# A change to a kernel

A Trainium2 kernel in raw Bass. Each change is traced through the code before it is run; then its result is given, and at the end why.

## The inputs

From the reference program:

~~~python
kernel_name = 'mk_adaln_ffn_d1_seqx_r4_4a0a41'
~~~

The reference program's inputs, by name, type and shape:

~~~text
x: float32 [2, 1024, 256]
cond_1024: float32 [2, 256]
L0_cond_Wx: float32 [256, 256]
L0_cond_Wh: float32 [256, 256]
L0_cond_b: float32 [256]
L0_ffn_gate_w: float32 [8, 256]
L0_ffn_wg: float32 [8, 1024, 256]
L0_ffn_wu: float32 [8, 1024, 256]
L0_ffn_wd: float32 [8, 256, 1024]
~~~

## The kernel

This version passes the check below. Parts that the changes do not touch are left out, as marked.

~~~python
from contextlib import ExitStack
import concourse.bass as bass
from concourse import mybir
F32 = mybir.dt.float32
F16 = mybir.dt.float16
I32 = mybir.dt.int32
ALU = mybir.AluOpType
ACT = mybir.ActivationFunctionType
AX = mybir.AxisListType
P = 128
SCALE = 16.0
NEG = -3.0e38
PAD = 8
ROWS_AT = (4, 5, 6, 9)
ROWS_TURN_AT = (2, 3)
ENTRY_AT = (1, 33)
TILE_AT = (4, 34)
G_AT, U_AT = (0, 6), (3, 9)
SILU_AT, MUL_AT = (3, 4, 9, 10), (6, 7, 12, 13)
TURN_AT = (12, 13, 18, 19)
HI_AT, LO_AT = (14, 15, 20, 21), (16, 17, 22, 23)
DOWN_AT = (20, 21, 22, 23, 25, 26, 27, 28)
SHIFT_AT, Y_AT = 14, 29
TURN_X_AT, X_OUT_AT = (58, 19), ((59, 60), (20, 21))
TAKE_AT = (58, 19)
XW_AT = ((25, 27, 29, 31, 55, 57), (24, 26, 30, 32, 54, 56))
BURST_AT = (60, 61, 62, 63)
UPDATE_AT = (26, 27, 28, 29, 30, 31, 32, 33, 34, 35, 36, 37, 39, 40, 41, 42, 43, 45, 47, 50, 51, 52)
FIRST = 4
def build(nc, xT, x, h0T, wx, wh, bias, gateT, w_all, tok0, out):
    B, T, D = x.shape
    H = wh.shape[0]
    E = gateT.shape[2]
    KC = H // P
    TOK = B * T
    STEPS = P // B
    NBLK = T // STEPS
    PAIRS = NBLK // 2
    WIN = 2 * STEPS
    WCOL = w_all.shape[2]
    INNER = WCOL // (3 * KC)
    HALF = INNER // 2
    IC = INNER // P
    HC = IC // 2
    QC = IC // 4 * P
    GU = KC * 2 * INNER
    CHUNK = 512
    NCH = E * WCOL // CHUNK
    RING = 4
    REGION = TOK + P
    ROW = 2 * H
    ROWP = H + PAD
    WINDOW = 2 * E
    FQ = 2 * (NBLK - FIRST)
    LEAST = FQ + 4
    QMAX = FQ + 2 * TOK // P + E - 1
    NQ = QMAX + 2 * WINDOW
    RT = 21
    UP = len(UPDATE_AT)
    UP_FROM = 2
    assert KC == 2 and B == 2 and HALF == 512 and 2 * NCH <= 3 * STEPS and FIRST % 2 == 0
    rows_dram = nc.dram_tensor("expert_rows", (E * REGION + WINDOW * P, ROWP), F32, kind="Internal").ap()
    w_cols = w_all.rearrange("p e c -> p (e c)")
    with ExitStack() as ctx:
        def sb(name, shape, dt):
            return ctx.enter_context(nc.sbuf_tensor(name, shape, dt))
        def ps(name, shape, dt):
            return ctx.enter_context(nc.psum_tensor(name, shape, dt))
        def sem(name):
            return ctx.enter_context(nc.semaphore(name))
        w_hi = sb("w_hi", [P, E, WCOL], F16)
        w_lo = sb("w_lo", [P, E, WCOL], F16)
        w_hi_cols = w_hi[:].rearrange("p e c -> p (e c)")
        w_lo_cols = w_lo[:].rearrange("p e c -> p (e c)")
        ident32 = sb("ident32", [P, P], F32)
        ident16 = sb("ident16", [P, P], F16)
        tri = sb("tri", [P, P], F16)
        all1 = sb("all1", [P, P], F16)
        wx_sb = sb("wx_sb", [P, 2, H], F32)
        wh_hi = sb("wh_hi", [P, 2, H], F16)
        wh_lo = sb("wh_lo", [P, 2, H], F16)
        wh_hi_cols = wh_hi[:].rearrange("p k n -> p (k n)")
        b_sb = sb("b_sb", [1, H], F32)
        ones = sb("ones", [1, STEPS], F32)
        h0 = sb("h0", [P, 2, B], F32)
        hi = sb("hi", [P, 2, 2, P], F16)
        lo = sb("lo", [P, 2, 2, P], F16)
        xt = sb("xt", [P, 2, 2, P], F32)
        gate_hi = sb("gate_hi", [P, 2, E], F16)
        gate_lo = sb("gate_lo", [P, 2, E], F16)
        rev = sb("rev", [P, E], F32)
        base = sb("base", [P, E], F32)
        seen = sb("seen", [P, 2, E], F16)
        lg = sb("lg", [P, E], F32)
        lg2 = sb("lg2", [P, E], F32)
        pick = sb("pick", [P, E], F32)
        oh1 = sb("oh1", [P, E], F32)
        oh2 = sb("oh2", [P, E], F32)
        chosen = sb("chosen", [P, E], F16)
        rank = sb("rank", [P, E], F32)
        st = sb("st", [P, 8], F32)
# ... lines 102 to 118 left out
        xrow = sb("xrow", [P, ROWP], F32)
        xrow16 = xrow[:, 0:H].bitcast(F16)
        xrow_meta = xrow[:, H:H + 2]
        x_T = sb("x_T", [P, 2 * KC, P], F16)
        meta_in = sb("meta_in", [P, 2], F32)
        place_now = sb("place_now", [P, 1], I32)
        weight_now = sb("weight_now", [P, 1], F32)
        y_sb = sb("y_sb", [P, H], F32)
        arena = sb("arena", [P, 2 * INNER], F32)
        hid = arena[:, 0:INNER]
        hT_hi = arena[:, INNER:INNER + INNER // 2].bitcast(F16)
        hT_lo = arena[:, INNER + INNER // 2:2 * INNER].bitcast(F16)
        stage = arena[:].rearrange("p (a c) -> p a c", a=RING)
        wh_sb = stage[:, 0, :].rearrange("p (k n) -> p k n", k=2)
        gate_sb = stage[:, 1, 0:2 * E].rearrange("p (k e) -> p k e", k=2)
        bank = [ps(f"bank{n}", [P, 512], F32) for n in range(8)]
        xw = bank[0:2]
        h32 = bank[2]
        p_y = bank[6]
        misc = bank[7]
        p_x = misc[:, 0:ROW // 2].bitcast(F16)
        p_rows = p_x
        p_lg = misc[:, 0:E]
        p_rank = misc[:, 256:256 + E]
        p_cnt = misc[:, 320:320 + E]
        BETWEEN = dict(g=(bank[3], bank[3]), u=(bank[4], bank[4]), h=(bank[5], bank[5]))
        AFTER = dict(g=(bank[3], bank[0]), u=(bank[4], bank[1]), h=(bank[5], bank[2]))
        s_w = sem("weights_in")
        s_x = [sem("x_in0"), sem("x_in1")]
        s_st = [sem(f"stage_in{n}") for n in range(RING)]
        s_c = sem("consts_vector")
        s_cp = sem("consts_pool")
        s_padc = sem("pad_made")
        s_prep = sem("weights_split")
        s_xw = sem("xw_done")
        s_clr = sem("xw_cleared")
        s_pre = sem("preact")
        s_hi = sem("h_hi")
        s_h32 = sem("h_full")
        s_lo = sem("h_lo")
        s_lg = sem("logits")
        s_tr = sem("rows_turned")
# ... lines 161 to 187 left out
        def preact(i, t):
            c = i * P + (t // 2) * 4
            return xw[t % 2][:, c:c + 4]
        def is0(v):
            return isinstance(v, int) and v == 0
        def entry(eng, which, q):
            a = queue[0:1, which, q:q + 1] if isinstance(q, int) else queue[0:1, which, bass.ds(q, 1)]
            if which == 0:
                return nc.s_assert_within(eng.value_load(a), 0, E - 1, skip_runtime_bounds_check_because=(
                    "the queue's experts are counts of comparisons, and held at E - 1 when they are written"))
            return eng.value_load(a, min_val=0, max_val=E * REGION + (WINDOW - 1) * P)
        def tiles_left(eng):
            return eng.value_load(left, min_val=0, max_val=QMAX - LEAST)
        def split_of(blk, tt):
            n = blk * STEPS + tt - 4 if isinstance(blk, int) else -1
            return n if 0 <= n < 2 * NCH else None
        def half_stage(n):
            return stage[:, n // 2 % RING, (n % 2) * CHUNK // 2:(n % 2 + 1) * CHUNK // 2]
        def modes(pr, i):
            blk = pr * 2 + i if isinstance(pr, int) else None
            return dict(routes=blk != 0, tiles=blk is None or blk >= FIRST, ahead=blk is None or blk >= FIRST - 1,
                        last=blk == NBLK - 1)
        def tiles_last(eng):
            eng.wait_ge(s_up, UP * (NBLK - UP_FROM + 1))
            return tiles_left(eng)
        @block.sync
        def _(sp):
            sp.dma_start(wh_sb, wh.rearrange("(k p) n -> p k n", p=P)).then_inc(s_w, 16)
            sp.dma_start(wx_sb[:], wx.rearrange("(k p) n -> p k n", p=P)).then_inc(s_w, 16)
            sp.dma_start(b_sb[:], bias).then_inc(s_w, 16)
            sp.dma_start(h0[:], h0T).then_inc(s_w, 16)
            sp.dma_start(gate_sb, gateT).then_inc(s_w, 16)
            sp.dma_start(tok[:], tok0).then_inc(s_w, 16)
            for i in range(2):
                sp.dma_start(xt[:, i], xT[:, :, i * P:(i + 1) * P]).then_inc(s_x[i], 16)
            def load_x(blk, i):
                sp.wait_ge(s_xw, blk + 1)
                sp.dma_start(xt[:, i], xT[:, :, bass.ds((blk + 2) * P, P)]).then_inc(s_x[i], 16)
            def load_tile(q):
                if not is0(q):
                    sp.wait_ge(s_xtp, q)
                    sp.wait_ge(s_mt, 3 * q - 2)
                row = entry(sp, 1, q)
                sp.dma_start(xrow[:], rows_dram[bass.ds(row, P), :]).then_inc(s_xrow, 16)
            def load_tile_a(blk):
                sp.wait_ge(s_up, UP * (blk - UP_FROM + 1))
                sp.wait_ge(s_sc, 32 * blk)
                load_tile(2 * (blk + 1 - FIRST))
            sp.wait_ge(s_prep, 6)
            for c in range(NCH):
                if c >= RING:
                    sp.wait_ge(s_cl, 2 * (c - RING + 1))
                sp.dma_start(stage[:, c % RING], w_cols[:, c * CHUNK:(c + 1) * CHUNK]).then_inc(s_st[c % RING], 16)
                if c in (16, 48, 80):
                    load_x((c - 16) // 32, (c - 16) // 32 % 2)
            sp.dma_start(out[0:TOK, :], x.rearrange("b t d -> (b t) d")).then_inc(s_acc, 16)
            sp.wait_ge(s_padc, 3)
            sp.dma_start(out[TOK:TOK + P, :], pad[:, 0:H]).then_inc(s_acc, 16)
            for n in range(WINDOW):
                a = E * REGION + n * P
                sp.dma_start(rows_dram[a:a + P, :], pad[:]).then_inc(s_acc, 16)
            sp.wait_ge(s_acc, 16 * (2 + WINDOW))
            load_x(3, 1)
            load_tile_a(3)
            for blk in range(FIRST, NBLK - 2):
                load_tile(2 * (blk - FIRST) + 1)
                load_x(blk, blk % 2)
                load_tile_a(blk)
            for i in range(2):
                load_tile(2 * (NBLK - 2 + i - FIRST) + 1)
                if i == 1:
                    sp.wait_ge(s_cnt, 1)
                    sp.wait_ge(s_sc, 32 * (NBLK - 1))
                    for e in range(E):
                        n = sp.value_load(counts_i[0:1, e:e + 1], min_val=0, max_val=TOK - P)
                        for a in (0, P):
                            sp.dma_start(rows_dram[bass.ds(n + (e * REGION + a), P), :], pad[:]).then_inc(s_fill, 16)
                    sp.wait_ge(s_fill, 32 * E)
                load_tile_a(NBLK - 2 + i)
# ... lines 267 to 270 left out
            m = tiles_last(sp)
            with sp.Fori(FQ + 3, m + LEAST) as q:
                load_tile(q)
            sp.wait_ge(s_scat_last, 16)
        @block.tensor
        def _(pe):
            def xw_mm(i, p, q, start=False):
                m, k = q // 3, q % 3
                dst = xw[p][:, i * P:(i + 1) * P].rearrange("p (t c b) -> p t c b", c=2, b=B)[:, :, m, :]
                flags = dict(start=start, stop=False, skip_group_check=True)
                if k == 0:
                    return pe.matmul(dst, b_sb[0:1, m * P:(m + 1) * P], ones[0:1, :], **flags)
                mv = xt[:, i, k - 1, :].rearrange("p (t a b) -> p t a b", a=2, b=B)[:, :, p, :]
                return pe.matmul(dst, wx_sb[:, k - 1, m * P:(m + 1) * P], mv, **flags)
            def next_xw(blk, i, tt):
                for p in range(2):
                    if tt in XW_AT[p]:
                        q = XW_AT[p].index(tt)
                        if tt == min(XW_AT[0] + XW_AT[1]):
                            pe.wait_ge(s_x[1 - i], 16 * ((blk + 1) // 2 + 1) if isinstance(blk, int) else
                                       (blk - i) * 8 + 16 * (1 + i))
                        mm = xw_mm(1 - i, p, q)
                        if tt == max(XW_AT[0] + XW_AT[1]):
                            mm.then_inc(s_xw, 1)
            def route(i, gi, tt):
                if tt == 0:
                    n = 0
                    for k in range(2):
                        for hp, gp in ((hi, gate_hi), (hi, gate_lo), (lo, gate_hi)):
                            mm = pe.matmul(p_lg, hp[:, i, k, :], gp[:, k, :], start=(n == 0), stop=(n == 5))
                            n += 1
                    mm.then_inc(s_lg, 1)
                if tt in ROWS_TURN_AT:
                    pe.wait_ge(s_rt, gi * RT + 1)
                    src = hi if tt == ROWS_TURN_AT[0] else lo
                    for k in range(2):
                        c = (0 if tt == ROWS_TURN_AT[0] else H) + k * P
                        mm = pe.transpose(p_rows[:, c:c + P], src[:, i, k, :], ident16[:])
                    mm.then_inc(s_tr, 1)
                if tt == 14:
                    pe.wait_ge(s_rows, gi * 4 + 4)
                    pe.wait_ge(s_rt, gi * RT + 13)
                    pe.matmul(p_rank, tri[:], chosen[:], start=True, stop=False)
                    pe.matmul(p_rank, all1[:], seen[:, i, :], start=False, stop=True)
                    pe.matmul(p_cnt, all1[:], seen[:, 1 - i, :], start=False, stop=True,
                              skip_group_check=True).then_inc(s_rk, 1)
            def turn_x(q):
                pe.wait_ge(s_xrow, 16 * (q + 1))
                for c in range(2 * KC):
                    mm = pe.transpose(p_x[:, c * P:(c + 1) * P], xrow16[:, c * P:(c + 1) * P], ident16[:])
                mm.then_inc(s_xtp, 1)
            def gate_up(e, up, h, banks, n0, n1):
                prods = [(xpart, w, k) for k in range(KC) for xpart, w in ((k, w_hi), (KC + k, w_hi), (k, w_lo))]
                dst = banks["u" if up else "g"][h]
                for n in range(n0, n1):
                    xpart, w, k = prods[n]
                    a = k * 2 * INNER + up * INNER + h * HALF
                    rhs = w[:, bass.ds(e, 1), a:a + HALF].rearrange("p a c -> p (a c)")
                    mm = pe.matmul(dst[:], x_T[:, xpart, :], rhs, start=(n == 0), stop=(n == 3 * KC - 1),
                                   skip_group_check=True)
                if n1 == 3 * KC:
                    mm.then_inc(s_u if up else s_g, 1)
            def turn_hidden(q, j, banks):
                pe.wait_ge(s_hid, 4 * q + j + 2)
                h, half = j // 2, banks["h"][j // 2]
                if j % 2 == 0:
                    pe.wait_ge(s_hlo, 4 * q + 2 * h + (4 if banks is BETWEEN else 2))
                for n in range(HC // 2):
                    a = (j % 2) * QC + n * P
                    mm = pe.transpose(half[:, a:a + P], hid[:, j * QC + n * P:j * QC + (n + 1) * P], ident32[:])
                if j % 2:
                    mm.then_inc(s_th, 1)
            def down(e, q, c):
                if c % HC == 0:
                    pe.wait_ge(s_hlo, 4 * q + 6 + 2 * (c // HC))
                for n, (hp, w) in enumerate(((hT_hi, w_hi), (hT_hi, w_lo), (hT_lo, w_hi))):
                    rhs = w[:, bass.ds(e, 1), GU + c * H:GU + (c + 1) * H].rearrange("p a c -> p (a c)")
                    mm = pe.matmul(p_y[:, 0:H], hp[:, c * P:(c + 1) * P], rhs, start=(c == 0 and n == 0),
                                   stop=(c == IC - 1 and n == 2))
                if c == IC - 1:
                    mm.then_inc(s_d, 1)
            def keep_warm(n):
                while n > 0:
                    pe.matmul(bank[3][:, 0:min(n, 4) * P], wh_hi[:, 0, 0:P], wh_hi_cols[:, 0:min(n, 4) * P],
                              start=True, stop=True, skip_group_check=True)
                    n -= 4
            experts = {}
            def filler(blk, tt, tiles, last):
                if not tiles:
                    return 16 if blk == FIRST - 1 and tt in BURST_AT else 0
                xw_too = not last and tt in XW_AT[0] + XW_AT[1]
                if any(at <= tt < at + 12 for at in TILE_AT):
                    return 0
                if any(tt - at in TURN_AT for at in TILE_AT):
                    return 4
                if any(tt - at in DOWN_AT for at in TILE_AT):
                    return 0 if xw_too else 1
                return {0: 7, ROWS_TURN_AT[0]: 6, ROWS_TURN_AT[1]: 6, TURN_X_AT[0]: 5, TURN_X_AT[1]: 5}.get(tt, 8)
            def tile(blk, a, tt):
                q = 2 * (blk - FIRST) + a
                for up in range(2):
                    for h in range(2):
                        at = (G_AT, U_AT)[up][h]
                        if tt == at:
                            if h == 0 and not up:
                                pe.wait_ge(s_xt, 2 * q + 2)
                            pe.wait_ge(s_hid if up else s_sil, 4 * q + 2 * h + 1)
                        if at <= tt < at + 3:
                            gate_up(experts[a], up, h, BETWEEN, 2 * (tt - at), 2 * (tt - at) + 2)
                if tt in TURN_AT:
                    turn_hidden(q, TURN_AT.index(tt), BETWEEN)
                    if tt == TURN_AT[1]:
                        pe.wait_ge(s_sil, 4 * q + 5)
                if tt in DOWN_AT:
                    down(experts[a], q, DOWN_AT.index(tt))
            def step(blk, i, tt, routes, tiles, ahead, last):
                t = i * STEPS + tt
                n = blk * STEPS + tt
                pi, pt = (i, tt - 1) if tt else (1 - i, STEPS - 1)
                if tt in (2, 3):
                    pe.wait_ge(s_clr, 2 * blk + tt - 1)
                pe.wait_ge(s_hi, n + 1)
                for w in (wh_hi, wh_lo):
                    for m in range(2):
                        for k in range(2):
                            pe.matmul(preact(i, tt)[:, B * m:B * m + B], w[:, k, m * P:(m + 1) * P],
                                      hi[:, pi, k, B * pt:B * pt + B], start=False, stop=False, skip_group_check=True)
                pe.wait_ge(s_lo, n + 1)
                for m in range(2):
                    for k in range(2):
                        mm = pe.matmul(preact(i, tt)[:, B * m:B * m + B], wh_hi[:, k, m * P:(m + 1) * P],
                                       lo[:, pi, k, B * pt:B * pt + B], start=False, stop=False, skip_group_check=True)
                mm.then_inc(s_pre, 1)
                keep_warm(filler(blk, tt, tiles, last))
                for a in range(2):
                    if tiles and tt == ENTRY_AT[a]:
                        experts[a] = entry(pe, 0, 2 * (blk - FIRST) + a)
                if not last:
                    next_xw(blk, i, tt)
                if routes:
                    if tt == 0 and tiles:
                        pe.wait_ge(s_xt, 4 * (blk - FIRST) + 2)
                    route(1 - i, blk - 1, tt)
                if tiles:
                    tile(blk, 0, tt - TILE_AT[0])
                    tile(blk, 1, tt - TILE_AT[1])
                    if tt == TURN_X_AT[1]:
                        pe.wait_ge(s_up, UP * (blk - UP_FROM) + 1)
                        turn_x(2 * (blk - FIRST) + 1)
                if ahead and tt == TURN_X_AT[0]:
                    if not tiles:
                        pe.wait_ge(s_up, UP * (blk - UP_FROM) + 1)
                    turn_x(2 * (blk + 1 - FIRST))
            def pair(pr):
                for i in range(2):
                    for tt in range(STEPS):
                        step(pr * 2 + i, i, tt, **modes(pr, i))
            pe.wait_ge(s_c, 3)
            for _ in range(56):
                pe.matmul(bank[3][:, 0:P], all1[:], all1[:], start=True, stop=True, skip_group_check=True)
            pe.wait_ge(s_prep, 2)
            pe.wait_ge(s_x[0], 16)
            for p in range(2):
                for q in range(6):
                    mm = xw_mm(0, p, q, start=(q == 0))
            mm.then_inc(s_xw, 1)
            pe.wait_ge(s_prep, 6)
            pe.wait_ge(s_cp, 5)
            for pr in range(PAIRS):
                pair(pr)
            def all_gate_up(q, halves=(0, 1)):
                if 0 in halves:
                    experts[0] = entry(pe, 0, q)
                    pe.wait_ge(s_xt, 2 * q + 2)
                    pe.wait_ge(s_hid, 4 * q + 1)
                for h in halves:
                    for up in range(2):
                        gate_up(experts[0], up, h, AFTER, 0, 3 * KC)
            def all_turn(q):
                for j in range(4):
                    turn_hidden(q, j, AFTER)
            def all_down(q, turn=None):
                e = entry(pe, 0, q)
                for c in range(IC):
                    if c == HC and turn is not None:
                        turn_x(turn)
                    down(e, q, c)
# ... lines 458 to 484 left out
        def _(act):
            def route(gi, tt):
                if tt in ROWS_AT:
                    n = ROWS_AT.index(tt)
                    act.wait_ge(s_tr, gi * 2 + 2)
                    if n == 0 and not is0(gi):
                        act.wait_ge(s_sc, gi * 32)
                    cols = slice((n % 2) * H, (n % 2 + 1) * H)
                    act.copy(rows16[:, n // 2, cols], p_rows[:, cols]).then_inc(s_rows, 1)
                if tt == 12:
                    act.wait_ge(s_rt, gi * RT + 10)
                    act.activation(st[:, 6:7], st[:, 5:6], ACT.Tanh, scale=0.5 / SCALE).then_inc(s_tanh, 1)
            def x_out(q, parts=(0, 1)):
                for n in parts:
                    act.wait_ge(s_xtp, q + 1)
                    act.copy(x_T[:, KC * n:KC * (n + 1), :].rearrange("p c t -> p (c t)"),
                             p_x[:, KC * n * P:KC * (n + 1) * P]).then_inc(s_xt, 1)
            def silu(q, j, banks):
                if j % 2 == 0:
                    act.wait_ge(s_g, 2 * q + 1 + j // 2)
                act.activation(hid[:, j * QC:(j + 1) * QC], banks["g"][j // 2][:, (j % 2) * QC:(j % 2 + 1) * QC],
                               ACT.Silu, scale=1 / SCALE).then_inc(s_sil, 1)
            def hidden_hi(q, j, banks):
                act.wait_ge(s_th, 2 * q + 1 + j // 2)
                act.copy(hT_hi[:, j * QC:(j + 1) * QC],
                         banks["h"][j // 2][:, (j % 2) * QC:(j % 2 + 1) * QC]).then_inc(s_hhi, 1)
            def weigh(q):
                act.wait_ge(s_d, q + 1)
                act.wait_ge(s_mt, 3 * q + 3)
                act.activation(y_sb[:], p_y[:, 0:H], ACT.Copy, scale=weight_now[:, 0:1]).then_inc(s_y, 1)
            def tile(blk, a, tt):
                q = 2 * (blk - FIRST) + a
                if tt in SILU_AT:
                    silu(q, SILU_AT.index(tt), BETWEEN)
                if tt in HI_AT:
                    hidden_hi(q, HI_AT.index(tt), BETWEEN)
                if tt == Y_AT:
                    weigh(q)
            def split(n):
                c, cols = n // 2, slice(n * CHUNK // 2, (n + 1) * CHUNK // 2)
                act.wait_ge(s_st[c % RING], 16 * (c // RING + 1))
                act.activation(w_hi_cols[:, cols], half_stage(n), ACT.Copy, scale=SCALE).then_inc(s_ch, 1)
            def step(blk, i, tt, routes, tiles, ahead, last):
                n = blk * STEPS + tt
                act.wait_ge(s_pre, n + 1)
                src = preact(i, tt).rearrange("p (c b) -> p c b", c=2)
                act.activation(hi[:, i, :, B * tt:B * tt + B], src, ACT.Tanh, scale=1 / SCALE).then_inc(s_hi, 1)
                act.activation(h32[:, 4 * (tt % 2):4 * (tt % 2) + 4], preact(i, tt), ACT.Tanh,
                               scale=1 / SCALE).then_inc(s_h32, 1)
                if routes:
                    route(blk - 1, tt)
                if tiles:
                    tile(blk, 0, tt - TILE_AT[0])
                    tile(blk, 1, tt - TILE_AT[1])
                    if tt in X_OUT_AT[1]:
                        x_out(2 * (blk - FIRST) + 1, (X_OUT_AT[1].index(tt),))
                if ahead and tt in X_OUT_AT[0]:
                    x_out(2 * (blk + 1 - FIRST), (X_OUT_AT[0].index(tt),))
                if split_of(blk, tt) is not None:
                    split(split_of(blk, tt))
            def pair(pr):
                for i in range(2):
                    for tt in range(STEPS):
                        step(pr * 2 + i, i, tt, **modes(pr, i))
            act.wait_ge(s_w, 96)
            act.activation(st[:, 7:8], h0[:, 0, 0:1], ACT.Silu).then_inc(s_sil, 1)
            act.copy(hi[:, 1, :, P - B:P], h0[:]).then_inc(s_hi, 1)
            for pr in range(PAIRS):
                pair(pr)
            def all_silu(q):
                for j in range(4):
                    silu(q, j, AFTER)
            def all_hi(q):
                for j in range(4):
                    hidden_hi(q, j, AFTER)
# ... lines 560 to 580 left out
        def _(v):
            def route(i, gi, tt):
                def done(k):
                    v.wait_ge(s_rt, gi * RT + k)
                def op(o):
                    o.then_inc(s_rt, 1)
# ... lines 587 to 643 left out
                if tt == 19:
# ... lines 645 to 647 left out
                    op(v.tensor_copy(slot[:], st[:, 2:4]))
            def update(n, k, flush=False):
                if k == 15:
                    regs["at"] = nc.s_assert_within(v.value_load(qi), 0, QMAX, skip_runtime_bounds_check_because=(
# ... lines 652 to 657 left out
                def each(a):
                    return a.unsqueeze(1).to_broadcast([1, WINDOW, E])
# ... lines 660 to 708 left out
            def times_up(q, j, banks):
                v.wait_ge(s_sil, 4 * q + 2 + j)
                v.wait_ge(s_u, 2 * q + 1 + j // 2)
                part = hid[:, j * QC:(j + 1) * QC]
                v.scalar_tensor_tensor(out=part, in0=banks["u"][j // 2][:, (j % 2) * QC:(j % 2 + 1) * QC],
                                       scalar=1 / SCALE, in1=part, op0=ALU.mult, op1=ALU.mult).then_inc(s_hid, 1)
            def hidden_lo(q, j, banks):
                v.wait_ge(s_hhi, 4 * q + 2 * (j // 2) + 2)
                cols = slice(j * QC, (j + 1) * QC)
                v.tensor_tensor(hT_lo[:, cols], banks["h"][j // 2][:, (j % 2) * QC:(j % 2 + 1) * QC],
                                hT_hi[:, cols], ALU.subtract).then_inc(s_hlo, 1)
            def take(q):
                v.wait_ge(s_xrow, 16 * (q + 1))
                if not is0(q):
                    v.wait_ge(s_mt, 3 * q)
                v.tensor_copy(meta_in[:], xrow_meta).then_inc(s_mt, 1)
            def shift(q):
                v.wait_ge(s_mt, 3 * q + 1)
                if not is0(q):
                    v.wait_ge(s_scat, 16 * q)
                v.tensor_copy(place_now[:], meta_in[:, 0:1]).then_inc(s_mt, 1)
                v.tensor_copy(weight_now[:], meta_in[:, 1:2]).then_inc(s_mt, 1)
            def tile(blk, a, tt):
                q = 2 * (blk - FIRST) + a
                if tt in MUL_AT:
                    times_up(q, MUL_AT.index(tt), BETWEEN)
                if tt in LO_AT:
                    hidden_lo(q, LO_AT.index(tt), BETWEEN)
                if tt == SHIFT_AT:
                    shift(q)
            def split(n):
                v.wait_ge(s_ch, n + 1)
                cols = slice(n * CHUNK // 2, (n + 1) * CHUNK // 2)
                v.scalar_tensor_tensor(out=w_lo_cols[:, cols], in0=half_stage(n), scalar=SCALE,
                                       in1=w_hi_cols[:, cols], op0=ALU.mult, op1=ALU.subtract).then_inc(s_cl, 1)
            def step(blk, i, tt, routes, tiles, ahead, last):
                n = blk * STEPS + tt
                v.wait_ge(s_h32, n + 1)
                v.tensor_tensor(lo[:, i, :, B * tt:B * tt + B],
                                h32[:, 4 * (tt % 2):4 * (tt % 2) + 4].rearrange("p (c b) -> p c b", c=2),
                                hi[:, i, :, B * tt:B * tt + B], ALU.subtract).then_inc(s_lo, 1)
                if tt < 2:
                    v.memset(xw[tt % 2][:, (1 - i) * P:(2 - i) * P], 0.0).then_inc(s_clr, 1)
                if split_of(blk, tt - 1) is not None:
                    split(split_of(blk, tt - 1))
                if routes:
                    route(1 - i, blk - 1, tt)
                    if not isinstance(blk, int) or blk >= UP_FROM:
                        if tt == 16:
                            update(blk - UP_FROM, 0)
                        if last and tt == 17:
                            v.wait_ge(s_up, UP * (blk - UP_FROM) + 1)
                            v.tensor_copy(counts_i[:], cnt).then_inc(s_cnt, 1)
                        if tt in UPDATE_AT[1:]:
                            update(blk - UP_FROM, UPDATE_AT.index(tt))
                if tiles:
                    tile(blk, 0, tt - TILE_AT[0])
                    tile(blk, 1, tt - TILE_AT[1])
                    if tt == TAKE_AT[1]:
                        take(2 * (blk - FIRST) + 1)
                if ahead and tt == TAKE_AT[0]:
                    take(2 * (blk + 1 - FIRST))
            def pair(pr):
                for i in range(2):
                    for tt in range(STEPS):
                        step(pr * 2 + i, i, tt, **modes(pr, i))
            v.memset(ones[:], 1.0).then_inc(s_c, 1)
            v.memset(all1[:], 1.0).then_inc(s_c, 1)
            v.memset(seen[:], 0.0).then_inc(s_c, 1)
            v.memset(rows[:, :, H:], 0.0)
            v.memset(had, 0.0)
            v.memset(place, 0.0)
            v.memset(qi.bitcast(F32), 0.0).then_inc(s_hlo, 4)
            v.memset(floor, -2.0).then_inc(s_hid, 1)
            v.wait_ge(s_w, 96)
            v.tensor_scalar(wx_sb[:], wx_sb[:], SCALE, None, ALU.mult).then_inc(s_prep, 1)
            v.tensor_scalar(b_sb[:], b_sb[:], SCALE, None, ALU.mult).then_inc(s_prep, 1)
            v.tensor_scalar(wh_hi[:], wh_sb, SCALE, None, ALU.mult).then_inc(s_prep, 1)
            v.tensor_scalar(gate_hi[:], gate_sb, SCALE, None, ALU.mult).then_inc(s_prep, 1)
            v.wait_ge(s_prep, 4)
            v.scalar_tensor_tensor(out=wh_lo[:], in0=wh_sb, scalar=SCALE, in1=wh_hi[:],
                                   op0=ALU.mult, op1=ALU.subtract).then_inc(s_prep, 1)
            v.scalar_tensor_tensor(out=gate_lo[:], in0=gate_sb, scalar=SCALE, in1=gate_hi[:],
                                   op0=ALU.mult, op1=ALU.subtract).then_inc(s_prep, 1)
            v.wait_ge(s_hi, 1)
            v.tensor_tensor(lo[:, 1, :, P - B:P], h0[:], hi[:, 1, :, P - B:P], ALU.subtract).then_inc(s_lo, 1)
            v.wait_ge(s_cp, 5)
            v.wait_ge(s_padc, 3)
# ... lines 797 to 799 left out
            def all_times_up(q):
                for j in range(4):
                    times_up(q, j, AFTER)
            def all_lo(q):
                for j in range(4):
                    hidden_lo(q, j, AFTER)
# ... lines 806 to 831 left out
        def _(pool):
            def iota(out, pattern, base_, mult=0):
                return pool.iota(out, pattern, base=base_, channel_multiplier=mult,
                                 allow_small_or_imprecise_dtypes=True)
            pool.memset(ident32[:], 0.0).then_inc(s_cp, 1)
            pool.memset(tri[:], 1.0).then_inc(s_cp, 1)
            pool.memset(tri8, 1.0).then_inc(s_padc, 1)
            pool.memset(pad[:], 0.0).then_inc(s_padc, 1)
            pool.wait_ge(s_cp, 2)
            pool.affine_select(out=ident32[:], in_=ident32[:], compare_op=ALU.not_equal, fill=1.0, base=0,
                               pattern=[[-1, P]], channel_multiplier=1).then_inc(s_cp, 1)
            pool.affine_select(out=tri[:], in_=tri[:], compare_op=ALU.is_gt, fill=0.0, base=0,
                               pattern=[[1, P]], channel_multiplier=-1)
            iota(rev[:], [[-1, E]], E)
            iota(base[:], [[REGION, E]], 0).then_inc(s_cp, 1)
            pool.wait_ge(s_cp, 4)
            pool.tensor_copy(ident16[:], ident32[:]).then_inc(s_cp, 1)
            pool.wait_ge(s_padc, 2)
            pool.affine_select(out=tri8, in_=tri8, compare_op=ALU.is_ge, fill=0.0, base=0,
                               pattern=[[1, E], [-1, E]], channel_multiplier=0)
            iota(irow, [[1, WINDOW]], 0)
            iota(qrow, [[P, NBLK]], P)
            iota(frow, [[P, NBLK]], 1)
            iota(pad[:, H:H + 1], [[0, 1]], TOK, 1).then_inc(s_padc, 1)
            routed = pool.alloc_register("routed_count")
            ready = pool.alloc_register("ready_count")
            pool.reg_mov(routed, RT)
            pool.reg_mov(ready, 1)
            def scatter_rows():
                pool.wait_ge(s_cp, 5)
                pool.wait_ge(s_rt, routed)
                for k in range(2):
                    pool.indirect_dma_start(rows_dram, bass.IndirectOffsetOnAxis(ap=slot[:, k:k + 1], axis=0),
                                            rows[:, k, :], None).then_inc(s_sc, 16)
                pool.reg_add(routed, routed, RT)
            def add_results(s=s_scat):
                pool.wait_ge(s_acc, 16 * (2 + WINDOW))
                pool.wait_ge(s_y, ready)
                pool.indirect_dma_start(out, bass.IndirectOffsetOnAxis(ap=place_now[:, 0:1], axis=0),
                                        y_sb[:], None, compute_op=ALU.add).then_inc(s, 16)
                pool.reg_add(ready, ready, 1)
            for _ in range(FIRST - 1):
                scatter_rows()
            for blk in range(FIRST, NBLK + 1):
                if blk == NBLK:
                    pool.wait_ge(s_fill, 32 * E)
                scatter_rows()
                add_results()
                add_results()
            m = tiles_last(pool)
            with pool.Fori(FQ + 2, m + LEAST - 1):
                add_results()
            add_results(s_scat_last)
def kernel(x, cond_1024, L0_cond_Wx, L0_cond_Wh, L0_cond_b, L0_ffn_gate_w, L0_ffn_wg, L0_ffn_wu, L0_ffn_wd):
# ... lines 886 to 892 left out
    kc = d // P
    def chunks(m):
        return np.ascontiguousarray(m.reshape(kc, P, *m.shape[1:]).swapaxes(0, 1))
    wg = a(L0_ffn_wg).transpose(2, 0, 1).reshape(kc, P, e, 1, inner)
    wu = a(L0_ffn_wu).transpose(2, 0, 1).reshape(kc, P, e, 1, inner)
    gu = np.concatenate([wg, wu], axis=3).transpose(1, 2, 0, 3, 4).reshape(P, e, -1)
    dn = a(L0_ffn_wd).transpose(2, 0, 1).reshape(inner // P, P, e, d).transpose(1, 2, 0, 3).reshape(P, e, -1)
    arrays = {
        "xT": chunks(x.transpose(2, 1, 0).reshape(d, t * b)),
        "x_in": np.ascontiguousarray(x),
        "h0T": chunks(a(cond_1024).T),
        "wx_in": np.ascontiguousarray(a(L0_cond_Wx)),
        "wh_in": np.ascontiguousarray(a(L0_cond_Wh)),
        "bias_in": np.ascontiguousarray(a(L0_cond_b)).reshape(1, -1),
        "gateT": chunks(a(L0_ffn_gate_w).T),
        "w_all": np.ascontiguousarray(np.concatenate([gu, dn], axis=2)),
        "tok0": np.array([[(p % b) * t + p // b] for p in range(P)], np.float32),
    }
    nc = bacc.Bacc("TRN2", target_bir_lowering=False, num_devices=1, dynamic_dma_scratch_size=4096)
    args = [nc.dram_tensor(k, v.shape, mybir.dt.from_np(v.dtype), kind="ExternalInput").ap() for k, v in arrays.items()]
    out = nc.dram_tensor("out", (b * t + P, d), F32, kind="ExternalOutput").ap()
    build(nc, *args, out)
    result = run_bass_kernel_spmd(nc, [arrays], core_ids=[0])
    return result.results[0]["out"][:b * t].reshape(b, t, d)
~~~

## The check

Each version is built for the chip and then run in the instruction-level simulator with its race detector on. The run must end, and the outputs must be finite and agree with the reference within bounds. A version can fail by a data race, a semaphore race, a deadlock, NaN or inf, wrong values, a read of memory that it has not written, or a refusal by the build. The simulator fills memory that was never written with NaN and refuses most reads of bytes that still belong to an earlier tile. The race detector takes semaphore waits and drains, with what follows from them, as order. Queue order serves between TensorE's matmuls and transposes, except in the row-tile case below; on another engine it does not order a compute instruction's write after an earlier compute instruction's read, whatever the distance. It also counts as data races, when nothing orders them, two engines on one PSUM bank and 32-partition quadrant, reads included; two matmuls from different row tiles of one tiling mode into one bank and quadrant; and two Pool instructions in which different Q7 cores both read or both write the same 16 partitions, the cores being counted from each operand's start partition. A wait on an engine's compute instruction covers its earlier compute instructions. Most reads of SBUF or PSUM bytes last written under another tensor's name are refused, padding included.

## Change 1, to the kernel above

~~~diff
--- before.py
+++ after.py
@@ -23,7 +23,8 @@
 SHIFT_AT, Y_AT = 14, 29
 TURN_X_AT, X_OUT_AT = (58, 19), ((59, 60), (20, 21))
 TAKE_AT = (58, 19)
-XW_AT = ((25, 27, 29, 31, 55, 57), (24, 26, 30, 32, 54, 56))
+XW_AT = (24, 25, 26, 27, 29, 30, 31, 32, 54, 55, 56, 57)
+X_HI_AT, X_LO_AT = 22, 23
 BURST_AT = (60, 61, 62, 63)
 UPDATE_AT = (26, 27, 28, 29, 30, 31, 32, 33, 34, 35, 36, 37, 39, 40, 41, 42, 43, 45, 47, 50, 51, 52)
 FIRST = 4
@@ -76,16 +77,20 @@
         ident16 = sb("ident16", [P, P], F16)
         tri = sb("tri", [P, P], F16)
         all1 = sb("all1", [P, P], F16)
-        wx_sb = sb("wx_sb", [P, 2, H], F32)
         wh_hi = sb("wh_hi", [P, 2, H], F16)
         wh_lo = sb("wh_lo", [P, 2, H], F16)
         wh_hi_cols = wh_hi[:].rearrange("p k n -> p (k n)")
-        b_sb = sb("b_sb", [1, H], F32)
-        ones = sb("ones", [1, STEPS], F32)
+        wx_hi = sb("wx_hi", [P, 2, H], F16)
+        wx_lo = sb("wx_lo", [P, 2, H], F16)
+        b_sb = sb("b_sb", [P, 2], F32)
+        seed = sb("seed", [P, STEPS // 2, 2, B], F32)
+        seed_cols = seed[:].rearrange("p t c b -> p (t c b)")
         h0 = sb("h0", [P, 2, B], F32)
         hi = sb("hi", [P, 2, 2, P], F16)
         lo = sb("lo", [P, 2, 2, P], F16)
-        xt = sb("xt", [P, 2, 2, P], F32)
+        xt = sb("xt", [P, 2, P], F32)
+        x_hi = sb("x_hi", [P, 2, P], F16)
+        x_lo = sb("x_lo", [P, 2, P], F16)
         gate_hi = sb("gate_hi", [P, 2, E], F16)
         gate_lo = sb("gate_lo", [P, 2, E], F16)
         rev = sb("rev", [P, E], F32)
@@ -130,6 +135,7 @@
         hT_lo = arena[:, INNER + INNER // 2:2 * INNER].bitcast(F16)
         stage = arena[:].rearrange("p (a c) -> p a c", a=RING)
         wh_sb = stage[:, 0, :].rearrange("p (k n) -> p k n", k=2)
+        wx_sb = stage[:, 2, :].rearrange("p (k n) -> p k n", k=2)
         gate_sb = stage[:, 1, 0:2 * E].rearrange("p (k e) -> p k e", k=2)
         bank = [ps(f"bank{n}", [P, 512], F32) for n in range(8)]
         xw = bank[0:2]
@@ -144,14 +150,17 @@
         BETWEEN = dict(g=(bank[3], bank[3]), u=(bank[4], bank[4]), h=(bank[5], bank[5]))
         AFTER = dict(g=(bank[3], bank[0]), u=(bank[4], bank[1]), h=(bank[5], bank[2]))
         s_w = sem("weights_in")
-        s_x = [sem("x_in0"), sem("x_in1")]
+        s_x = sem("x_in")
         s_st = [sem(f"stage_in{n}") for n in range(RING)]
         s_c = sem("consts_vector")
         s_cp = sem("consts_pool")
         s_padc = sem("pad_made")
         s_prep = sem("weights_split")
         s_xw = sem("xw_done")
-        s_clr = sem("xw_cleared")
+        s_clr = sem("xw_seeded")
+        s_bits = sem("xw_banks_written")
+        s_xhi = sem("x_hi_made")
+        s_xlo = sem("x_lo_made")
         s_pre = sem("preact")
         s_hi = sem("h_hi")
         s_h32 = sem("h_full")
@@ -213,16 +222,15 @@
         @block.sync
         def _(sp):
             sp.dma_start(wh_sb, wh.rearrange("(k p) n -> p k n", p=P)).then_inc(s_w, 16)
-            sp.dma_start(wx_sb[:], wx.rearrange("(k p) n -> p k n", p=P)).then_inc(s_w, 16)
+            sp.dma_start(wx_sb, wx.rearrange("(k p) n -> p k n", p=P)).then_inc(s_w, 16)
             sp.dma_start(b_sb[:], bias).then_inc(s_w, 16)
             sp.dma_start(h0[:], h0T).then_inc(s_w, 16)
             sp.dma_start(gate_sb, gateT).then_inc(s_w, 16)
             sp.dma_start(tok[:], tok0).then_inc(s_w, 16)
-            for i in range(2):
-                sp.dma_start(xt[:, i], xT[:, :, i * P:(i + 1) * P]).then_inc(s_x[i], 16)
-            def load_x(blk, i):
-                sp.wait_ge(s_xw, blk + 1)
-                sp.dma_start(xt[:, i], xT[:, :, bass.ds((blk + 2) * P, P)]).then_inc(s_x[i], 16)
+            sp.dma_start(xt[:], xT[:, :, 0:P]).then_inc(s_x, 16)
+            def load_x(blk):
+                sp.wait_ge(s_xlo, blk)
+                sp.dma_start(xt[:], xT[:, :, blk * P:(blk + 1) * P]).then_inc(s_x, 16)
             def load_tile(q):
                 if not is0(q):
                     sp.wait_ge(s_xtp, q)
@@ -233,13 +241,15 @@
                 sp.wait_ge(s_up, UP * (blk - UP_FROM + 1))
                 sp.wait_ge(s_sc, 32 * blk)
                 load_tile(2 * (blk + 1 - FIRST))
-            sp.wait_ge(s_prep, 6)
+            sp.wait_ge(s_prep, 7)
             for c in range(NCH):
                 if c >= RING:
                     sp.wait_ge(s_cl, 2 * (c - RING + 1))
                 sp.dma_start(stage[:, c % RING], w_cols[:, c * CHUNK:(c + 1) * CHUNK]).then_inc(s_st[c % RING], 16)
+                if c == 0:
+                    load_x(1)
                 if c in (16, 48, 80):
-                    load_x((c - 16) // 32, (c - 16) // 32 % 2)
+                    load_x((c - 16) // 32 + 2)
             sp.dma_start(out[0:TOK, :], x.rearrange("b t d -> (b t) d")).then_inc(s_acc, 16)
             sp.wait_ge(s_padc, 3)
             sp.dma_start(out[TOK:TOK + P, :], pad[:, 0:H]).then_inc(s_acc, 16)
@@ -247,11 +257,11 @@
                 a = E * REGION + n * P
                 sp.dma_start(rows_dram[a:a + P, :], pad[:]).then_inc(s_acc, 16)
             sp.wait_ge(s_acc, 16 * (2 + WINDOW))
-            load_x(3, 1)
+            load_x(5)
             load_tile_a(3)
             for blk in range(FIRST, NBLK - 2):
                 load_tile(2 * (blk - FIRST) + 1)
-                load_x(blk, blk % 2)
+                load_x(blk + 2)
                 load_tile_a(blk)
             for i in range(2):
                 load_tile(2 * (NBLK - 2 + i - FIRST) + 1)
@@ -274,24 +284,21 @@
             sp.wait_ge(s_scat_last, 16)
         @block.tensor
         def _(pe):
-            def xw_mm(i, p, q, start=False):
-                m, k = q // 3, q % 3
+            def xw_mm(i, n):
+                m, p, k = n // 12, n // 6 % 2, n // 3 % 2
+                w, xpart = ((wx_hi, x_hi), (wx_hi, x_lo), (wx_lo, x_hi))[n % 3]
                 dst = xw[p][:, i * P:(i + 1) * P].rearrange("p (t c b) -> p t c b", c=2, b=B)[:, :, m, :]
-                flags = dict(start=start, stop=False, skip_group_check=True)
-                if k == 0:
-                    return pe.matmul(dst, b_sb[0:1, m * P:(m + 1) * P], ones[0:1, :], **flags)
-                mv = xt[:, i, k - 1, :].rearrange("p (t a b) -> p t a b", a=2, b=B)[:, :, p, :]
-                return pe.matmul(dst, wx_sb[:, k - 1, m * P:(m + 1) * P], mv, **flags)
+                mv = xpart[:, k, :].rearrange("p (t a b) -> p t a b", a=2, b=B)[:, :, p, :]
+                return pe.matmul(dst, w[:, k, m * P:(m + 1) * P], mv, start=False, stop=False, skip_group_check=True)
             def next_xw(blk, i, tt):
-                for p in range(2):
-                    if tt in XW_AT[p]:
-                        q = XW_AT[p].index(tt)
-                        if tt == min(XW_AT[0] + XW_AT[1]):
-                            pe.wait_ge(s_x[1 - i], 16 * ((blk + 1) // 2 + 1) if isinstance(blk, int) else
-                                       (blk - i) * 8 + 16 * (1 + i))
-                        mm = xw_mm(1 - i, p, q)
-                        if tt == max(XW_AT[0] + XW_AT[1]):
-                            mm.then_inc(s_xw, 1)
+                if tt in XW_AT:
+                    q = XW_AT.index(tt)
+                    if q == 0:
+                        pe.wait_ge(s_xlo, blk + 2)
+                    for n in range(2 * q, 2 * q + 2):
+                        mm = xw_mm(1 - i, n)
+                    if q == len(XW_AT) - 1:
+                        mm.then_inc(s_xw, 1)
             def route(i, gi, tt):
                 if tt == 0:
                     n = 0
@@ -358,14 +365,14 @@
             def filler(blk, tt, tiles, last):
                 if not tiles:
                     return 16 if blk == FIRST - 1 and tt in BURST_AT else 0
-                xw_too = not last and tt in XW_AT[0] + XW_AT[1]
+                xw_too = not last and tt in XW_AT
                 if any(at <= tt < at + 12 for at in TILE_AT):
                     return 0
                 if any(tt - at in TURN_AT for at in TILE_AT):
                     return 4
                 if any(tt - at in DOWN_AT for at in TILE_AT):
                     return 0 if xw_too else 1
-                return {0: 7, ROWS_TURN_AT[0]: 6, ROWS_TURN_AT[1]: 6, TURN_X_AT[0]: 5, TURN_X_AT[1]: 5}.get(tt, 8)
+                return {0: 5, ROWS_TURN_AT[0]: 6, ROWS_TURN_AT[1]: 6, TURN_X_AT[0]: 5, TURN_X_AT[1]: 5}.get(tt, 8)
             def tile(blk, a, tt):
                 q = 2 * (blk - FIRST) + a
                 for up in range(2):
@@ -387,8 +394,8 @@
                 t = i * STEPS + tt
                 n = blk * STEPS + tt
                 pi, pt = (i, tt - 1) if tt else (1 - i, STEPS - 1)
-                if tt in (2, 3):
-                    pe.wait_ge(s_clr, 2 * blk + tt - 1)
+                if not last and tt == XW_AT[0]:
+                    pe.wait_ge(s_clr, 2 * blk + 4)
                 pe.wait_ge(s_hi, n + 1)
                 for w in (wh_hi, wh_lo):
                     for m in range(2):
@@ -425,16 +432,21 @@
                 for i in range(2):
                     for tt in range(STEPS):
                         step(pr * 2 + i, i, tt, **modes(pr, i))
-            pe.wait_ge(s_c, 3)
+            pe.wait_ge(s_c, 1)
+            for p in range(2):
+                mm = pe.matmul(xw[p][:, 0:2 * P].rearrange("p (a c) -> p a c", a=2), all1[:],
+                               all1[:].unsqueeze(1).to_broadcast([P, 2, P]), start=True, stop=True,
+                               skip_group_check=True)
+            mm.then_inc(s_bits, 1)
             for _ in range(56):
                 pe.matmul(bank[3][:, 0:P], all1[:], all1[:], start=True, stop=True, skip_group_check=True)
-            pe.wait_ge(s_prep, 2)
-            pe.wait_ge(s_x[0], 16)
-            for p in range(2):
-                for q in range(6):
-                    mm = xw_mm(0, p, q, start=(q == 0))
+            pe.wait_ge(s_prep, 3)
+            pe.wait_ge(s_xlo, 1)
+            pe.wait_ge(s_clr, 2)
+            for n in range(24):
+                mm = xw_mm(0, n)
             mm.then_inc(s_xw, 1)
-            pe.wait_ge(s_prep, 6)
+            pe.wait_ge(s_prep, 7)
             pe.wait_ge(s_cp, 5)
             for pr in range(PAIRS):
                 pair(pr)
@@ -540,12 +552,18 @@
                         x_out(2 * (blk - FIRST) + 1, (X_OUT_AT[1].index(tt),))
                 if ahead and tt in X_OUT_AT[0]:
                     x_out(2 * (blk + 1 - FIRST), (X_OUT_AT[0].index(tt),))
+                if not last and tt == X_HI_AT:
+                    act.wait_ge(s_x, 16 * (blk + 2))
+                    act.wait_ge(s_xw, blk + 1)
+                    act.copy(x_hi[:], xt[:]).then_inc(s_xhi, 1)
                 if split_of(blk, tt) is not None:
                     split(split_of(blk, tt))
             def pair(pr):
                 for i in range(2):
                     for tt in range(STEPS):
                         step(pr * 2 + i, i, tt, **modes(pr, i))
+            act.wait_ge(s_x, 16)
+            act.copy(x_hi[:], xt[:]).then_inc(s_xhi, 1)
             act.wait_ge(s_w, 96)
             act.activation(st[:, 7:8], h0[:, 0, 0:1], ACT.Silu).then_inc(s_sil, 1)
             act.copy(hi[:, 1, :, P - B:P], h0[:]).then_inc(s_hi, 1)
@@ -747,8 +765,11 @@
                 v.tensor_tensor(lo[:, i, :, B * tt:B * tt + B],
                                 h32[:, 4 * (tt % 2):4 * (tt % 2) + 4].rearrange("p (c b) -> p c b", c=2),
                                 hi[:, i, :, B * tt:B * tt + B], ALU.subtract).then_inc(s_lo, 1)
-                if tt < 2:
-                    v.memset(xw[tt % 2][:, (1 - i) * P:(2 - i) * P], 0.0).then_inc(s_clr, 1)
+                if tt < 2 and not last:
+                    v.tensor_copy(xw[tt % 2][:, (1 - i) * P:(2 - i) * P], seed_cols).then_inc(s_clr, 1)
+                if not last and tt == X_LO_AT:
+                    v.wait_ge(s_xhi, blk + 2)
+                    v.tensor_tensor(x_lo[:], xt[:], x_hi[:], ALU.subtract).then_inc(s_xlo, 1)
                 if split_of(blk, tt - 1) is not None:
                     split(split_of(blk, tt - 1))
                 if routes:
@@ -772,7 +793,6 @@
                 for i in range(2):
                     for tt in range(STEPS):
                         step(pr * 2 + i, i, tt, **modes(pr, i))
-            v.memset(ones[:], 1.0).then_inc(s_c, 1)
             v.memset(all1[:], 1.0).then_inc(s_c, 1)
             v.memset(seen[:], 0.0).then_inc(s_c, 1)
             v.memset(rows[:, :, H:], 0.0)
@@ -781,11 +801,20 @@
             v.memset(qi.bitcast(F32), 0.0).then_inc(s_hlo, 4)
             v.memset(floor, -2.0).then_inc(s_hid, 1)
             v.wait_ge(s_w, 96)
-            v.tensor_scalar(wx_sb[:], wx_sb[:], SCALE, None, ALU.mult).then_inc(s_prep, 1)
-            v.tensor_scalar(b_sb[:], b_sb[:], SCALE, None, ALU.mult).then_inc(s_prep, 1)
+            v.tensor_scalar(wx_hi[:], wx_sb, SCALE, None, ALU.mult).then_inc(s_prep, 1)
+            v.tensor_scalar(seed[:], b_sb[:].unsqueeze(1).unsqueeze(3).to_broadcast([P, STEPS // 2, 2, B]),
+                            SCALE, None, ALU.mult).then_inc(s_prep, 1)
+            v.wait_ge(s_prep, 2)
+            v.wait_ge(s_bits, 1)
+            v.tensor_copy(xw[0][:, 0:P], seed_cols).then_inc(s_clr, 1)
+            v.tensor_copy(xw[1][:, 0:P], seed_cols).then_inc(s_clr, 1)
+            v.wait_ge(s_xhi, 1)
+            v.tensor_tensor(x_lo[:], xt[:], x_hi[:], ALU.subtract).then_inc(s_xlo, 1)
+            v.scalar_tensor_tensor(out=wx_lo[:], in0=wx_sb, scalar=SCALE, in1=wx_hi[:],
+                                   op0=ALU.mult, op1=ALU.subtract).then_inc(s_prep, 1)
             v.tensor_scalar(wh_hi[:], wh_sb, SCALE, None, ALU.mult).then_inc(s_prep, 1)
             v.tensor_scalar(gate_hi[:], gate_sb, SCALE, None, ALU.mult).then_inc(s_prep, 1)
-            v.wait_ge(s_prep, 4)
+            v.wait_ge(s_prep, 5)
             v.scalar_tensor_tensor(out=wh_lo[:], in0=wh_sb, scalar=SCALE, in1=wh_hi[:],
                                    op0=ALU.mult, op1=ALU.subtract).then_inc(s_prep, 1)
             v.scalar_tensor_tensor(out=gate_lo[:], in0=gate_sb, scalar=SCALE, in1=gate_hi[:],
@@ -903,7 +932,7 @@
         "h0T": chunks(a(cond_1024).T),
         "wx_in": np.ascontiguousarray(a(L0_cond_Wx)),
         "wh_in": np.ascontiguousarray(a(L0_cond_Wh)),
-        "bias_in": np.ascontiguousarray(a(L0_cond_b)).reshape(1, -1),
+        "bias_in": np.ascontiguousarray(a(L0_cond_b).reshape(kc, P).T),
         "gateT": chunks(a(L0_ffn_gate_w).T),
         "w_all": np.ascontiguousarray(np.concatenate([gu, dn], axis=2)),
         "tok0": np.array([[(p % b) * t + p // b] for p in range(P)], np.float32),
~~~

### Trace

1. Hunks in order.
 - `XW_AT` becomes one tuple of 12 steps, and `X_HI_AT, X_LO_AT = 22, 23` are added.
 - SBUF: `wx_sb` and `ones` go; `wx_hi`, `wx_lo`, `seed`, `x_hi`, `x_lo` come; `b_sb` is [P, 2] and `xt` is single-buffered. `wx_sb` becomes a view of stage slot 2.
 - Semaphores: one `s_x`, plus new `s_bits`, `s_xhi`, `s_xlo`; `s_clr` now counts seeds.
 - SP: `load_x(blk)` waits on `s_xlo`, and `s_prep` goes to 7.
 - PE: fp16 `xw_mm`, two matmuls per step in `next_xw`, a different filler, the `s_clr` wait at tt 2 and 3 replaced by one at tt 24, and a preamble that sets the bits of banks 0 and 1.
 - ACT: copy to `x_hi` at tt 22.
 - DVE: seed copies for memsets, `x_lo` at tt 23, new preamble.
 - Host: bias is laid out as [P, kc].

2. Bias and seed. `reshape(kc, P).T` puts bias[m*128+p] at b_sb[p, m]. The seed is [P, 32, 2, 2], 128 columns, in the (t c b) order of `preact`, whose four columns start at i*P + (t//2)*4. It is written by DVE before `v.wait_ge(s_prep, 2)`, and the seed copies follow. This closes.

3. Written bits. The two preamble matmuls write 256 columns of banks 0 and 1 on 128 partitions with start=True. `all1` is ready at `s_c` 1. DVE overwrites columns 0:128 after `s_bits` 1. The Trainium skill says VectorE writes leave the bits alone, and a matmul without `first_mm` adds where they are set. So `start=False` adds onto the seed. Columns 128:256 are seeded at steps 0 and 1 of block 0. The values come out right.

4. Preamble counts. `s_prep`: wx_hi 1, seed 2, wx_lo 3, wh_hi 4, gate_hi 5, then wh_lo and gate_lo reach 7. `wait_ge(s_prep, 5)` covers wh_hi and gate_hi. Stage slots 0, 1 and 2 are last read before 7, and SP overwrites them only after `wait_ge(s_prep, 7)`. Six DMAs still feed `s_w`, 96. `s_c` now ends at 2, and the PE waits for 1. A wait for 3 in a left-out line cannot be checked here.

5. Does the single `xt` buffer race or stall? Load 0 gives `s_x` 16. `load_x(1)` waits `s_xlo` 1, which follows `s_xhi` 1, so both reads are finished. Block 0, tt 22: ACT waits `s_x` 32 and `s_xw` 1; DVE at tt 23 waits `s_xhi` 2 and gives `s_xlo` 2; the PE at tt 24 waits `s_xlo` 2. For a middle trip, c = 48 needs `s_cl` 90 (step 94) and `load_x(3)` needs `s_xlo` 3 (step 87). Block 4: `load_x(6)` waits `s_xlo` 6, made at its tt 23. The last load is block NBLK-1, and ACT at block NBLK-2 waits for 16*NBLK. Counts agree and no cycle shows.

6. The removed wait at tt 2 and 3. Before, step 2 had `pe.wait_ge(s_clr, 2 * blk + 1)` ahead of its first matmul. In block 0, DVE step 0 waits `s_h32` 1, makes lo (`s_lo` 2), and then copies the seed into `xw[0][:, 128:256]`, bank 0. Is that copy ordered with the PE's step 2, whose `preact(0, 2)` is bank 0, columns 4:8?
 - PE step 2 first waits `s_hi` 3, from ACT step 1.
 - ACT step 1 waits `s_pre` 2, from PE step 1.
 - PE step 1 waits `s_lo` 2, which is the lo made before the copy.
 - `s_lo` 3, which would cover the copy, is waited for only after the first eight matmuls of step 2.
 Nothing else intervenes: block 0 has no routes or tiles, and ACT's hi precedes its split. The columns differ, but the bank and the quadrants are the same. The same holds for `xw[1]` at DVE step 1 against PE step 3, where `s_hi` 4 leads back only to `s_lo` 3. The new wait `s_clr` 2*blk+4 stands at tt 24, too late for this. The Trainium skill's PSUM page says any two different engines on one bank and 32-partition quadrant collide, disjoint columns included.

7. `XW_AT` and bank parity. The old table put p = 0 at odd steps (25, 27, ...) and p = 1 at even ones, so `next_xw` wrote the bank that ACT was not reading. Now q = 0 at tt 24 gives n = 0, 1 and p = n // 6 % 2 = 0. In step 24 the PE ends the recurrence with `mm.then_inc(s_pre, 1)`, and ACT then reads `preact(0, 24)` in bank 0 twice. The PE goes on to `xw_mm` in bank 0 with no wait on `s_h32` or `s_hi` 26. Its waits at that step, `s_clr` 4, `s_hi` 25, `s_lo` 25 and `s_xlo` 2, come from before ACT's read. Again two engines share a bank unordered. At tt 27, q = 4 (tuple index of 27 is 3) needs checking.

8. Correction to the last index: 27 is q = 3, so n = 6, 7 and p = 1; tt 27 is odd, so ACT reads bank 1. That collides as well.

9. The remaining places. `x_hi` is rewritten only after `s_xw` blk+1, which covers the PE's readers; `x_lo` follows through `s_xhi`. The preamble matmuls wait `s_clr` 2 and `s_xlo` 1. The new fp16 operands are all in SBUF, the seeds go to PSUM as fp32, and SBUF changes by little. DVE's seed copy itself follows `s_h32`, so ACT's read in that step is ordered before it.

10. Weighing. The numbers and counts hold, and no stall appears. Two orderings are missing on every schedule: the seed copy of step 0 against the PE's step 2 in bank 0, met first in block 0, and `next_xw` against ACT's read from tt 24. Either should be reported as a PSUM bank conflict before any output is compared, so a data race is expected.

Verdict before the run: it fails with a data race (chance of passing: 3 in 100).

### Result

The version failed with a data race.

~~~text
PsumBankConflict: PSUM bank conflict (core 0): PE WRITE(bank0) and the earlier DVE WRITE(bank0) both use PSUM bank 0, partitions 0-31, and nothing orders them: the earlier instruction is DVE instruction #20 and engine PE is only synchronized with DVE instructions through #19.
Prior Instruction I-26840 : DVE TensorCopy out=[dt.float32@bank0_set+128:[[512, 128], [1, 128]]] in=[dt.float32@seed_set:[[128, 128], [1, 128]]]  update:S[xw_seeded]++1
Current Instruction I-1106 :  PE Matmult wait:S[h_hi]>=3 out=[dt.float32@bank0_set+4:[[512, 128], [1, 2]]] in=[dt.float16@hi_set+2:[[512, 128], [1, 2]], dt.float16@wh_hi_set:[[512, 128], [1, 128]]] start_tensor_calc=False stop_tensor_calc=False tile_size=(128, 128) tile_position=(0, 0) 
~~~

## Trying a fix

Step 6 found it: DVE #20 is the seed `tensor_copy` at bank0+128; the PE matmul at bank0+4 waits only `h_hi` 3, covering DVE through #19. A repair needs `s_clr` waits at tt 2 and 3, counting two preamble seeds. Steps 7 and 8's parity fault is mended too.

~~~diff
--- before.py
+++ after.py
@@ -286,5 +286,5 @@
         def _(pe):
             def xw_mm(i, n):
-                m, p, k = n // 12, n // 6 % 2, n // 3 % 2
+                p, m, k = n // 12, n // 6 % 2, n // 3 % 2
                 w, xpart = ((wx_hi, x_hi), (wx_hi, x_lo), (wx_lo, x_hi))[n % 3]
                 dst = xw[p][:, i * P:(i + 1) * P].rearrange("p (t c b) -> p t c b", c=2, b=B)[:, :, m, :]
@@ -296,5 +296,7 @@
                     if q == 0:
                         pe.wait_ge(s_xlo, blk + 2)
-                    for n in range(2 * q, 2 * q + 2):
+                    p = 1 - tt % 2
+                    first = 12 * p + 2 * [at for at in XW_AT if at % 2 == tt % 2].index(tt)
+                    for n in range(first, first + 2):
                         mm = xw_mm(1 - i, n)
                     if q == len(XW_AT) - 1:
@@ -395,6 +397,6 @@
                 n = blk * STEPS + tt
                 pi, pt = (i, tt - 1) if tt else (1 - i, STEPS - 1)
-                if not last and tt == XW_AT[0]:
-                    pe.wait_ge(s_clr, 2 * blk + 4)
+                if not last and tt in (2, 3):
+                    pe.wait_ge(s_clr, 2 * blk + tt + 1)
                 pe.wait_ge(s_hi, n + 1)
                 for w in (wh_hi, wh_lo):
~~~

Seeds of a block bring `s_clr` to 2*blk+3 and 2*blk+4, so each bank is waited for before the PE returns to it; the last block makes no seed and takes no wait. Six even and six odd steps cover twelve products per bank, always in the bank ACT is not reading. The preamble still covers all 24. The remaining risk is a left-out `s_c` wait or a hidden second fault; the printed chains show neither. Chance of passing: 85 in 100.

The patched version passed the check.

The pass confirms that the patched version builds, ends with right values and shows no bank conflict; it was not run on a chip. The patch cures the fault: the tensor engine waits for each seed before it returns to that bank. The fp16 products, seeds and single `xt` stay; of the change, the moving of the `s_clr` wait to tt 24 is taken back, and the products are dealt to the steps by bank. No run tested the parity hunks alone, so their need rests on the code.

## Why change 1 failed

The PSUM page of the Trainium skill states the deciding rule: two engines may not access one bank and 32-partition quadrant at the same time, disjoint columns included. Before the change, the `memset` stood where the seed copy stands, protected by the removed wait. The same rule decides the `next_xw` writes: the old table kept them in the bank that the scalar engine was not reading in that step.

On a chip (not run) nothing arbitrates; when the accesses overlap, the page gives `PSUM_COLLISION` and a mostly dropped vector write, here the bias seed.

The trace in hindsight. The forecast before the first run was right. Step 6 decided it, and its chain holds. Step 7's "q = 4" is false; the index of 27 is 3, as step 8 corrects, giving n = 6, 7 and p = 1. The message confirms that the removed wait was needed. The second fault, `next_xw` writing bank 0 at tt 24 while the scalar engine may be reading `preact(0, 24)`, was not reached by the failing run. The code supports it, and the patched version removes it with `p = 1 - tt % 2`: bank 1 at even steps and bank 0 at odd ones. Step 4 left open a wait for `s_c` 3 in the left-out lines. The patch does not touch `s_c`, and the patched version ran to its end, so no such wait blocks the kernel.

To carry over. When a semaphore wait is moved later because its data are needed later, check whether it also kept two engines off one PSUM bank and 32-partition quadrant; and when matmuls are rescheduled between steps, recheck which bank and quadrant the other engines read or write in each step.
